# A change to a kernel

A Trainium2 kernel in raw Bass. Each change is traced through the code before it is run; then its result is given, and at the end why.

## The inputs

The reference program's inputs, by name, type and shape:

~~~text
x: float32 [2, 512, 512]
ctx_768: float32 [2, 8192, 384]
L0_xattn_Wq: float32 [512, 512]
L0_xattn_bq: float32 [512]
L0_xattn_Wk: float32 [384, 512]
L0_xattn_bk: float32 [512]
L0_xattn_Wv: float32 [384, 512]
L0_xattn_bv: float32 [512]
L0_xattn_W1: float32 [512, 1024]
L0_xattn_b1: float32 [1024]
L0_xattn_W2: float32 [1024, 512]
L0_xattn_b2: float32 [512]
L0_attn_ln1_g: float32 [512]
L0_attn_ln1_b: float32 [512]
L0_attn_ln2_g: float32 [512]
L0_attn_ln2_b: float32 [512]
L0_attn_rms_w: float32 [512]
L0_attn_in_proj_w: float32 [512, 1024]
L0_attn_conv_w: float32 [512, 4]
L0_attn_conv_b: float32 [512]
L0_attn_x_proj_w: float32 [512, 96]
L0_attn_dt_proj_w: float32 [64, 512]
L0_attn_dt_proj_b: float32 [512]
L0_attn_A_log: float32 [512, 16]
L0_attn_D_param: float32 [512]
L0_attn_out_proj_w: float32 [512, 512]
L0_attn_ffn_w1: float32 [512, 2048]
L0_attn_ffn_b1: float32 [2048]
L0_attn_ffn_w2: float32 [2048, 512]
L0_attn_ffn_b2: float32 [512]
L0_ffn_W_fc: float32 [2048, 512]
L0_ffn_b_fc: float32 [2048]
L0_ffn_A_fc: float32 [16, 512]
L0_ffn_B_fc: float32 [2048, 16]
L0_ffn_W_proj: float32 [512, 2048]
L0_ffn_b_proj: float32 [512]
L0_ffn_A_proj: float32 [16, 2048]
L0_ffn_B_proj: float32 [512, 16]
~~~

## The kernel

This version passes the check below. Parts that the changes do not touch are left out, as marked.

~~~python
from contextlib import ExitStack
import numpy as np
import concourse.bass as bass
from concourse import mybir
P = 128
F32 = mybir.dt.float32
F32R = mybir.dt.float32r
ALU = mybir.AluOpType
ACT = mybir.ActivationFunctionType
AX = mybir.AxisListType
NB = 2
NTOK = 512
NT = NTOK // P
D = 512
KD = D // P
SEQ = 8192
CD = 384
KC = CD // P
NH = 16
HD = D // NH
HG = P // HD
NG = NH // HG
CH = 1024
NCH = SEQ // CH
MT = CH // P
# ... lines 26 to 29 left out
VE = 2 * HE
F1 = 2 * D
F2 = 4 * D
NS = 16
RK = 64
TAPS = 4
# ... lines 36 to 55 stand in the diff
LEAD_SIDE = [(kind, g, i) for kind, g in (("K", 0), ("V", 0), ("V", 1), ("K", 1)) for i in range(2)]
LEAD_BANKS = O_BANK, SIDE_BANK
def slot_of(u):
    return 1 if u == PAIRS - 1 else u % P_SLOTS
def slot_age(u):
    return next(d for d in range(1, PAIRS) if slot_of((u - d) % PAIRS) == slot_of(u))
PV_CREDIT = 4
def step_units(last):
# ... lines 64 to 103 stand in the diff
S_ALL = KD * S_PER
BC_PARTS = 4
STAGES = [("ln_q_T", NT), ("q", KD), ("att_T", NT), ("xw1", F1 // P), ("xw2", NT), ("rms_T", NT),
          ("xz", 2 * KD), ("dbc", 1), ("dt", KD), ("ssm", KD), ("mix_out", NT), ("ln2_T", NT),
          ("ffn1", F2 // P), ("ffn2", NT), ("ln3_T", NT), ("lora1", 1), ("fc", F2 // P), ("lora2", 1),
# ... lines 109 to 122 left out
def emit(nc, t_in, out, stop=None):
    with ExitStack() as ctx:
        def sem(name):
            return ctx.enter_context(nc.semaphore(name))
        def sb(name, shape, dt=F32, c=ctx):
            return c.enter_context(nc.sbuf_tensor(name, shape, dt))
        wfc_q = nc.dram_tensor("wfc_q", (P, KD * F2), F32, kind="Internal").ap()
        wproj_q = nc.dram_tensor("wproj_q", (P, KD * F2), F32, kind="Internal").ap()
        bc_rows = nc.dram_tensor("bc_rows", (2 * NS * NTOK,), F32, kind="Internal").ap()
        s_ident = sem("s_ident")
        s_eps = sem("s_eps")
# ... lines 134 to 140 stand in the diff
        s_qstored = [sem(f"s_qstored{i}") for i in range(2)]
        s_vch = sem("s_vch")
        s_pre = sem("s_pre")
        s_carry = sem("s_carry")
        s_bar = sem("s_bar")
        s_x = sem("s_x")
# ... lines 147 to 150 left out
        s_free = [sem(f"s_free{i}") for i in range(8)]
        s_norm = sem("s_norm")
        s_qsplit = sem("s_qsplit")
# ... lines 154 to 160 stand in the diff
        s_sfree = sem("s_sfree")
        s_kvh = sem("s_kvh")
        s_ks = [sem(f"s_ks{g}") for g in range(NG)]
        s_fin = sem("s_fin")
        s_dm = sem("s_dm")
        s_nm = sem("s_nm")
        s_mrow = [sem(f"s_mrow{g}") for g in range(NG)]
# ... lines 168 to 195 left out
        ps = ctx.enter_context(nc.psum_tensor("ps", [P, 8, 512], F32))
        ident = sb("ident", [P, P])
        Wk = sb("Wk", [P, KC, D])
        Wv = sb("Wv", [P, KC, D])
        cols = sb("cols", [P, 96])
        stats = sb("stats", [P, NT, 6])
        mv = sb("mv", [P, NT, 2])
        std = sb("std", [P, NT])
# ... lines 204 to 209 stand in the diff
                     ("dt_b", KD), ("Dp", KD), ("ffn_b1", F2 // P), ("b_fc", F2 // P), ("eps", 1)):
            COL[n] = (at, k)
            at += k
        def col(n, i=0):
            return cols[:, COL[n][0] + i:COL[n][0] + i + 1]
# ... lines 215 to 222 stand in the diff
        Oacc = sb("Oacc", [P, NH * NT, HE], c=att)
        m_run = sb("m_run", [P, NH * NT], c=att)
        qscope = ExitStack()
# ... lines 226 to 229 left out
        QH = sb("QH", [P, KD, NTOK], F32R, qscope)
        QL = sb("QL", [P, KD, NTOK], F32R, qscope)
        qscope.close()
        ks = sb("ks", [P, NH, CH], F32R, att)
        KH = sb("KH", [P, CH], F32R, att)
        KL = sb("KL", [P, CH], F32R, att)
        cT = sb("cT", [P, KC, CH], c=att)
        V = sb("V", [P, NG, MT * HG, VE], F32R, att)
# ... lines 238 to 248 left out
        nm = sb("nm", [P, HG * NT], c=att)
        al = sb("al", [P, HG * NT], c=att)
        Th = sb("Th", [HG * NT, P], F32R, att)
        Tl = sb("Tl", [HG * NT, P], F32R, att)
# ... lines 253 to 272 left out
        BC = sb("BC", [P, 2, NS, NTOK], c=mscope)
# ... lines 274 to 296 left out
        def carry(eng):
            eng.sem_inc(s_carry)
        def barrier(eng, b, n):
            carry(eng)
            eng.drain().then_inc(s_bar, 1)
            eng.wait_ge(s_bar, b * (5 * N_BARRIERS) + 5 * (n + 1))
            carry(eng)
        def unit_ready(eng, b, w):
            eng.wait_ge(s_ready[w % 8], b * READY_USES[w % 8] + READY_AT[w])
        def unit_free(eng, b, w):
            eng.wait_ge(s_free[w % 8], b * DENSE_USES[w % 8] + (w // 8 + 1))
        def unit_emptied(eng, b, w):
            eng.wait_ge(s_free[w % 8], b * DENSE_USES[w % 8] + (w // 8 + 2))
        class Place:
            def __init__(self, b, c, last):
                self.b, self.last = b, last
                self.k = b * NCH + c
                self.steps, self.tail = LAST if last else BODY
                self.pos = LAST_POS if last else BODY_POS
                self.base = [b * ALL_N[q] + (c * BODY_N[q] + LEAD_N[q]) for q in range(2)]
                self.groups = b * (NCH * NG) + c * NG
                self.heads = b * (NCH * NH) + c * NH
            def work(self, x):
                return self.base[0] + (self.pos[0][x] + 1)
# ... lines 321 to 334 stand in the diff
            def __init__(self, b):
                super().__init__(b, 0, False)
                self.pos, self.base = LEAD_POS, [b * n for n in ALL_N]
        def chunks(eng, b, run):
            with eng.Fori(0, NCH - 1) as c:
                run(Place(b, c, False))
# ... lines 341 to 358 stand in the diff
                             ).then_inc(s_x, 16)
                sp.dma_start(Wq[:], t_in["Wq"].rearrange("(k p) n -> p k n", p=P)).then_inc(s_wq, 16)
                for g in range(NG):
                    unit_emptied(sp, b, UNIT["q"] + g)
                for j in range(HG):
                    hi = QH[j * HD:(j + 1) * HD, :, :].bitcast(F32)
                    lo = QL[j * HD:(j + 1) * HD, :, :].bitcast(F32)
                    for r, src in enumerate((hi, hi, lo)):
# ... lines 367 to 372 stand in the diff
                    for j in range(HG):
                        hi = KH[j * HD:(j + 1) * HD, :].bitcast(F32)
                        lo = KL[j * HD:(j + 1) * HD, :].bitcast(F32)
                        for r, src in enumerate((hi, lo, hi)):
# ... lines 377 to 391 stand in the diff
                def chunk(at, c):
                    for g in range(NG):
# ... lines 394 to 403 stand in the diff
                barrier(sp, b, 2)
                sp.dma_start(m1b[:], t_in["m1b"]).then_inc(s_w["m1b"], 16)
                sp.dma_start(xw1[:], t_in["W1"].rearrange("(k p) n -> p k n", p=P)).then_inc(s_w["w1"], 16)
                sp.dma_start(xw2[:], t_in["W2"].rearrange("(k p) n -> p k n", p=P)).then_inc(s_w["w2"], 16)
                sp.dma_start(x_res[:], t_in["x"][bass.ds(b, 1)].rearrange("b (t p) d -> p (b t) d", p=P)
                             ).then_inc(s_xr, 16)
                sp.dma_start(w_in[:], t_in["in_proj"].rearrange("(k p) n -> p k n", p=P)).then_inc(s_w["in"], 16)
                sp.dma_start(w_x[:], t_in["x_proj"].rearrange("(k p) n -> p k n", p=P)).then_inc(s_w["m2s"], 16)
                sp.dma_start(w_dt[:], t_in["dt_proj"]).then_inc(s_w["m2s"], 16)
                barrier(sp, b, 3)
                unit_ready(sp, b, UNIT["xz"] + 2 * KD - 1)
                sp.dma_start(w_out, t_in["out_proj"].rearrange("(k p) n -> p k n", p=P)).then_inc(s_w["outp"], 16)
# ... lines 416 to 419 left out
                for i in range(BC_PARTS):
                    n = NS // BC_PARTS * NTOK
                    for a in range(2):
                        src = bc_rows[a * NS * NTOK + i * n:a * NS * NTOK + (i + 1) * n]
                        dst = BC[:, a, i * NS // BC_PARTS:(i + 1) * NS // BC_PARTS, :]
# ... lines 425 to 427 left out
                sp.dma_start(m3b[:], t_in["m3b"]).then_inc(s_w["m3b"], 16)
                sp.dma_start(wA[:].rearrange("p (k n) -> p k n", k=KD),
                             t_in["ffn_w1"].rearrange("(k p) n -> p k n", p=P)).then_inc(s_w["f1"], 16)
                sp.dma_start(wB[:].rearrange("p (k n) -> p k n", k=F2 // P),
                             t_in["ffn_w2"].rearrange("(k p) n -> p k n", p=P)).then_inc(s_w["f2"], 16)
                barrier(sp, b, 4)
                for name, dst in (("A_fcT", lAf), ("A_projT", lAp)):
                    sp.dma_start(dst[:], t_in[name].rearrange("(k p) n -> p k n", p=P)).then_inc(s_w["fc"], 16)
                for name, dst in (("B_fcT", lBf), ("B_projT", lBp)):
                    sp.dma_start(dst[:], t_in[name]).then_inc(s_w["fc"], 16)
# ... lines 438 to 447 left out
        def _(pool):
            pool.memset(ident[:], 0.0).then_inc(s_ident, 1)
            pool.wait_ge(s_ident, 1)
            pool.affine_select(out=ident[:], in_=ident[:], compare_op=ALU.not_equal, fill=1.0, base=0,
                               pattern=[[-1, P]], channel_multiplier=1).then_inc(s_ident, 1)
            for i in range(2):
# ... lines 454 to 459 stand in the diff
                pool.wait_ge(s_zero, b + 1)
                barrier(pool, b, 1)
                constants = [(V[:, :, :, HD:HE], 1.0), (V[:, :, :, VE - 1:VE], 0.0)]
                constants += [(ks[3 * HD:SROWS, g * HG:(g + 1) * HG, :], 1.0) for g in range(NG)]
                for i, (dst, value) in enumerate(constants):
                    pool.memset(dst.bitcast(F32), value).then_inc(s_ones, 1)
                    pool.wait_ge(s_ones, b * (2 + NG) + (i + 1))
                    carry(pool)
                def rescale(at, of, g):
                    pool.wait_ge(s_alpha, at.groups + (of + 1))
                    r = slice(g * HG * NT, (g + 1) * HG * NT)
                    pool.tensor_tensor(Oacc[:, r, :], Oacc[:, r, :],
                                       al[:].unsqueeze(2).broadcast_to([P, HG * NT, HE]),
                                       ALU.mult).then_inc(s_resc, 1)
                    pool.wait_ge(s_resc, at.groups + (of + 1))
                def low_halves(at, u):
                    pool.wait_ge(s_hi, at.k * PAIRS + (u + 1))
# ... lines 477 to 480 left out
                def add_out(at, x):
                    pool.wait_ge(s_wfree, at.work(x) + WORK_BANKS)
                    h = x[1]
                    r = slice(h * NT, (h + 1) * NT)
                    pool.tensor_tensor(Oacc[:, r, :], Oacc[:, r, :],
                                       osum[:, h % 2, :].rearrange("p (t e) -> p t e", t=NT),
                                       ALU.add).then_inc(s_oacc, 1)
                def chunk(at):
                    for u in range(PAIRS):
                        if u > 0:
                            low_halves(at, u - 1)
# ... lines 492 to 500 stand in the diff
                rescale(LeadIn(b), 0, 0)
                carry(pool)
                chunks(pool, b, chunk)
                barrier(pool, b, 2)
                barrier(pool, b, 3)
                for i in range(S_ALL):
                    e, q = divmod(i, S_PER)
# ... lines 508 to 513 left out
                    pool.tensor_tensor(bx[:, i % S_SLOTS, :, :], BC[:, 0, S_STEP * q:S_STEP * (q + 1), :],
                                       dx[:, e, :].unsqueeze(1).broadcast_to([P, S_STEP, NTOK]),
                                       ALU.mult).then_inc(s_bx, 1)
                barrier(pool, b, 4)
# ... lines 518 to 524 stand in the diff
                dve.wait_ge(s_free[i], 1)
            dve.memset(stats[:, 0, 0:1], 0.0).then_inc(s_wfree, WORK_BANKS)
            dve.wait_ge(s_wfree, WORK_BANKS)
# ... lines 528 to 553 stand in the diff
                def link(ins):
                    n[0] += 1
                    ins.then_inc(s_vch, 1)
                    dve.wait_ge(s_vch, b * VCH_PER + n[0])
                def empties(ins, w):
                    ins.then_inc(s_free[w % 8], 1)
                    unit_emptied(dve, b, w)
                roots = [0]
                def layernorm(t, src, dst, gain=None, shift=None, rms=False, signal=None):
# ... lines 563 to 567 left out
                    if rms:
                        link(dve.tensor_tensor(var, mean, mean, ALU.mult))
                        dve.tensor_tensor(var, variance, var, ALU.add).then_inc(s_var, 1)
                    else:
                        dve.tensor_scalar(var, variance, 0.0, None, ALU.add).then_inc(s_var, 1)
# ... lines 573 to 575 left out
                    if rms:
                        last = dve.scalar_tensor_tensor(dst[:, t, :], src[:, t, :], root, gain, ALU.mult,
                                                        ALU.mult)
                    else:
                        last = dve.tensor_scalar(dst[:, t, :], src[:, t, :], mean, root, ALU.subtract,
                                                 ALU.mult)
                        if gain is not None:
                            link(last)
                            link(dve.tensor_tensor(dst[:, t, :], dst[:, t, :], gain, ALU.mult))
                            last = dve.tensor_tensor(dst[:, t, :], dst[:, t, :], shift, ALU.add)
                    if signal is not None:
                        last.then_inc(signal, 1)
                    else:
                        link(last)
                def turned(stage, dst):
                    for t in range(NT):
                        unit_ready(dve, b, UNIT[stage] + t)
# ... lines 593 to 598 stand in the diff
                for t in range(NT):
                    layernorm(t, xin, xq, signal=s_norm)
                turned("ln_q_T", xqT)
                for g in range(KD):
                    w = UNIT["q"] + g
                    unit_ready(dve, b, w)
                    dve.tensor_scalar(QH[:, g, :], bank(w), col("bq", g), None, ALU.add
                                      ).then_inc(s_qsplit, 1)
                    dve.wait_ge(s_qsplit, b * NG + (g + 1))
                    dve.scalar_tensor_tensor(QL[:, g, :], bank(w), col("bq", g), QH[:, g, :].bitcast(F32),
                                             ALU.add, ALU.subtract).then_inc(s_free[w % 8], 1)
                barrier(dve, b, 1)
                def empty_side(at, x):
                    dve.wait_ge(s_side, at.side(x))
                    src = ps[:, at.side_bank(x), :]
                    if x[0] == "K":
                        if x[1] > 0:
                            keys_stacked(dve, at, x[1] - 1)
                        part = slice(x[2] * 512, (x[2] + 1) * 512)
                        dve.tensor_scalar(KH[:, part], src, col("bk", x[1] % NG), None, ALU.add
                                          ).then_inc(s_kvh, 1)
                        dve.wait_ge(s_kvh, kv_count(at, x))
# ... lines 621 to 639 stand in the diff
                    return at.groups * 4 + (4 * x[1] + 2 * (x[0] == "V") + x[2] + 1)
                def empty(at, x):
                    dve.wait_ge(s_work, at.work(x))
                    src = at.work_bank(x)
                    if x[0] == "A":
                        t, i = divmod(x[2], BLK)
                        dve.tensor_reduce(pm[:, x[1] % HG * NT + t, i:i + 1], src, AX.X, ALU.max
# ... lines 647 to 652 stand in the diff
                        dve.tensor_reduce(osum[:, x[1] % 2, :].rearrange("p (t e) -> p t e", t=NT),
                                          src[:, 0:NT * VE].rearrange("p (t a e) -> p t e a", t=NT, a=2),
                                          AX.X, ALU.add).then_inc(s_wfree, 1)
                def new_max(at, x):
                    of = x[1] // HG
                    n_fin = (at.groups + of) * 3
                    def fin_link(ins, i):
                        ins.then_inc(s_fin, 1)
# ... lines 661 to 663 left out
                    dve.wait_ge(s_wfree, at.work(x) + WORK_BANKS)
                    fin_link(dve.tensor_reduce(mc[:], pm[:], AX.X, ALU.max), 1)
                    fin_link(dve.tensor_tensor(mn[:], mc[:], m_run[:, r], ALU.max), 2)
                    dve.tensor_scalar(nm[:], mn[:], -1.0, None, ALU.mult).then_inc(s_nm, 1)
                    dve.tensor_tensor(dm[:], m_run[:, r], mn[:], ALU.subtract).then_inc(s_dm, 1)
                    dve.wait_ge(s_dm, at.groups + (of + 1))
                    fin_link(dve.tensor_copy(m_run[:, r], mn[:]), 3)
                def low_halves(at, u):
                    dve.wait_ge(s_hi, at.k * PAIRS + (u + 1))
                    i = slot_of(u)
                    dve.tensor_tensor(pl[:, i, LO_POOL:], pf[:, i, LO_POOL:],
                                      ph[:, i, LO_POOL:].bitcast(F32), ALU.subtract
# ... lines 676 to 698 stand in the diff
                dve.wait_ge(s_w["m1b"], b * 16 + 16)
                link(dve.reciprocal(m_run[:].unsqueeze(2), Oacc[:, :, HD:HE]))
                for t in range(NT):
                    o = Oacc[:].rearrange("p (h t) e -> p h t e", t=NT)[:, :, t, 0:HD]
                    r = m_run[:].rearrange("p (h t) -> p h t", t=NT)[:, :, t:t + 1]
                    link(dve.tensor_tensor(tn[:, t, :].rearrange("p (h d) -> p h d", h=NH), o,
                                           r.broadcast_to([P, NH, HD]), ALU.mult))
                    dve.tensor_tensor(tn[:, t, :], tn[:, t, :], m1b[:, 4, :], ALU.add).then_inc(s_norm, 1)
# ... lines 707 to 719 left out
                for f in range(KD):
# ... lines 721 to 725 left out
                    for j in range(1, TAPS):
                        last = dve.scalar_tensor_tensor(xc[:, f, :], xip[:, f, 1 + j:1 + j + NTOK],
# ... lines 728 to 731 left out
                    last.then_inc(s_conv, 1)
# ... lines 733 to 744 left out
                def gate(e):
# ... lines 746 to 749 left out
                    dve.tensor_tensor(zs[:, e, :], zs[:, e, :], xc[:, e, :], ALU.mult).then_inc(s_y, 1)
                for i in range(S_ALL):
# ... lines 752 to 757 left out
                    for s in range(S_STEP):
                        last = dve.tensor_tensor_scan(bx[:, slot, s, :], dA[:, slot, s, :],
                                                      bx[:, slot, s, :], 0.0, ALU.mult, ALU.add)
                    last.then_inc(s_scan, 1)
                    dve.wait_ge(s_scan, b * S_ALL + (i + 1))
                    dve.tensor_tensor(bx[:, slot, :, :], bx[:, slot, :, :],
                                      BC[:, 1, S_STEP * q:S_STEP * (q + 1), :], ALU.mult).then_inc(s_hc, 1)
# ... lines 765 to 789 left out
                for t in range(NT):
# ... lines 791 to 793 left out
                    dve.tensor_tensor(tn[:, t, :], tn[:, t, :], m3b[:, 3, :], ALU.add).then_inc(s_fin_out, 1)
# ... lines 795 to 797 left out
        def _(act):
            act.wait_ge(s_small, 64)
# ... lines 800 to 804 left out
            with act.Fori(0, NB) as b:
# ... lines 806 to 816 left out
                def shrink(at, of):
                    act.wait_ge(s_dm, at.groups + (of + 1))
                    act.activation(al[:], dm[:], ACT.Exp, scale=SCALE).then_inc(s_alpha, 1)
                def take_out(at, h):
                    act.wait_ge(s_pv, at.k * PAIRS + (PV_CREDIT + 4 * (h + 1)))
                    act.copy(ot[:, h % 2, :], ps[0:VE, O_BANK, :]).then_inc(s_ot, 1)
                def chunk(at):
                    for u in range(PAIRS):
                        act.wait_ge(s_sb, at.k * PAIRS + (u + 1))
                        act.wait_ge(s_pv, at.k * PAIRS + (u + 1 + PV_CREDIT - slot_age(u)))
                        i = slot_of(u)
                        bank_at = SB_BANK + 2 * (u % 2)
                        act.activation(pf[:, i, :].rearrange("p (a n) -> p a n", a=2),
                                       ps[:, bank_at:bank_at + 2, :], ACT.Exp, scale=SCALE
                                       ).then_inc(s_exp, 1)
                        if u % 4 == 1 and u > 4:
# ... lines 833 to 841 stand in the diff
                barrier(act, b, 2)
                for f in range(F1 // P):
# ... lines 844 to 846 left out
                for t in range(NT):
                    for _ in range(3):
# ... lines 849 to 866 left out
                for i in range(S_ALL):
# ... lines 868 to 872 left out
                    for s in range(S_STEP):
                        n = S_STEP * q + s
                        last = act.activation(dA[:, i % S_SLOTS, s, :], delta[:, e, :], ACT.Exp,
                                              scale=negA[:, e, n:n + 1])
                    last.then_inc(s_dA, 1)
# ... lines 878 to 892 left out
        def _(pe):
            pe.wait_ge(s_ident, 2)
            pe.wait_ge(s_small, 64)
            pe.drain().then_inc(s_pv, PV_CREDIT)
            with pe.Fori(0, NB) as b:
                tiles = [0]
                def turn(stage, src, base):
                    for t in range(NT):
                        w = UNIT[stage] + t
                        pe.wait_ge(s_norm, b * NORM_PER + (base + t + 1))
                        unit_free(pe, b, w)
                        for f in range(KD):
                            last = pe.transpose(bank(w)[:, f * P:(f + 1) * P], src[:, t, f * P:(f + 1) * P],
                                                ident[:])
                        last.then_inc(s_ready[w % 8], 1)
                def turned(base):
                    unit_emptied(pe, b, base + NT - 1)
                def product(w, pairs):
                    unit_free(pe, b, w)
                    for i, (lhsT, rhs) in enumerate(pairs):
                        m = lhsT.free_size()
                        last = pe.matmul(bank(w)[0:m, 0:rhs.free_size()], lhsT, rhs, start=(i == 0),
                                         stop=(i == len(pairs) - 1))
                    last.then_inc(s_ready[w % 8], 1)
                barrier(pe, b, 0)
                turn("ln_q_T", xq, 0)
                turned(UNIT["ln_q_T"])
                pe.wait_ge(s_wq, b * 16 + 16)
# ... lines 921 to 951 stand in the diff
                    if x[0] == "A":
                        h = x[1] % NH
                        t, i = divmod(x[2], BLK)
                        if h % HG == 0 and x[2] == 0:
# ... lines 956 to 961 stand in the diff
                            last = pe.transpose(dst[:, t * VE:(t + 1) * VE],
                                                ot[:, x[1] % 2, t * P:(t + 1) * P], ident[0:VE, 0:VE])
                    last.then_inc(s_work, 1)
                def scores(at, u):
                    h, j = divmod(u, MT // 2)
                    if j == 0 and h % HG == 0:
                        pe.wait_ge(s_mrow[h // HG], at.k * 32 + 32)
                    pe.wait_ge(s_exp, at.k * PAIRS + (u + 1))
                    for i in range(2):
                        m = 2 * j + i
                        last = pe.matmul(ps[:, SB_BANK + 2 * (u % 2) + i, :],
                                         ks[0:SROWS, h, m * P:(m + 1) * P], qs[0:SROWS, h, :],
                                         start=True, stop=True)
                    last.then_inc(s_sb, 1)
                def values(at, u):
# ... lines 977 to 979 left out
                    pe.wait_ge(s_hi, at.k * PAIRS + (u + 1))
                    pe.wait_ge(s_lo_pool, at.k * PAIRS + (u + 1))
                    pe.wait_ge(s_lo_dve, at.k * PAIRS + (u + 1))
                    for i in range(2):
                        for p in (ph, pl):
                            last = pe.matmul(ps[0:VE, O_BANK, :],
                                             V[:, h // HG, (2 * j + i) * HG + h % HG, :],
                                             p[:, slot_of(u), i * NTOK:(i + 1) * NTOK],
                                             start=(j == 0 and i == 0 and p is ph),
                                             stop=(j == MT // 2 - 1 and i == 1 and p is pl))
# ... lines 990 to 1022 stand in the diff
                barrier(pe, b, 2)
                turn("att_T", tn, NT)
# ... lines 1025 to 1044 left out
                for i in range(S_ALL):
# ... lines 1046 to 1050 left out
                    for s in range(S_STEP):
                        last = pe.matmul(bank(w), ident[:], bx[:, i % S_SLOTS, s, :], start=(q == 0 and s == 0),
                                         stop=(q == S_PER - 1 and s == S_STEP - 1))
                    last.then_inc(s_ysum, 1)
# ... lines 1055 to 1089 left out
def kernel(**inputs):
# ... lines 1091 to 1121 left out
    arrays, t_in = {}, {}
    for name, a in data.items():
        a = _np.ascontiguousarray(a)
        arrays[f"in_{name}"] = a
        t_in[name] = nc.dram_tensor(f"in_{name}", a.shape, _mybir.dt.from_np(a.dtype), kind="ExternalInput").ap()
# ... lines 1127 to 1130 left out
~~~

## The check

Each version is built for the chip and then run in the instruction-level simulator with its race detector on. The run must end, and the outputs must be finite and agree with the reference within bounds. A version can fail by a data race, a semaphore race, a deadlock, NaN or inf, wrong values, a read of memory that it has not written, or a refusal by the build. The simulator fills memory that was never written with NaN and refuses most reads of bytes that still belong to an earlier tile.

## Change 1, to the kernel above

~~~diff
--- before.py
+++ after.py
@@ -36,20 +36,23 @@
 LR = 16
 LORA_SCALE = 2.0
 QMAX = 127.0
+Q_PARTS = 4
+Q_POOL = 2560
 MAGIC = float(3 << 22)
 LOWEST = -3.0e38
 EPS = 1e-5
 PAIRS = NH * MT // 2
 SPG = PAIRS // NG
 A_UNITS = NT * BLK
-A_AHEAD = SPG + 5
+A_AHEAD = SPG + 4
 LO_POOL = 640
 WORK_BANKS = 2
 SB_BANK = 2
 O_BANK = 6
 SIDE_BANK = 7
-SIDE_AT = {0: ("K", 0), KC: ("K", 1), 2 * KC: ("V", 0), 3 * KC: ("V", 1)}
+SIDE_UNITS = [("K", 0), ("K", 1), ("V", 0), ("V", 1)]
 SIDE_AHEAD = 2
+PIECES = 2 * KC
 M_STEP = 13
 P_SLOTS = 3
 T_LAG = 8
@@ -64,40 +67,38 @@
     steps = []
     for u in range(PAIRS):
         g, j = divmod(u, SPG)
-        before, after, side, rows = [], [], None, None
-        of = g + SIDE_AHEAD
-        if j < 4 * KC and (not last or of < NG):
-            kind, i = SIDE_AT[j // KC * KC]
-            side = ((kind, of, i), j % KC)
-        if j == M_STEP and (not last or g + 1 < NG):
-            rows = ("M", g + 1, 0)
+        before, after, side = [], [], None
+        if not last or g + SIDE_AHEAD < NG:
+            n = len(SIDE_UNITS) * PIECES
+            lo, hi = n * j // SPG, n * (j + 1) // SPG
+            kind, i = SIDE_UNITS[lo // PIECES]
+            side = ((kind, g + SIDE_AHEAD, i), range(lo % PIECES, lo % PIECES + hi - lo))
         n = 2 * (u + A_AHEAD)
         for where, m in ((before, n), (after, n + 1)):
             if not last or m < NH * A_UNITS:
                 where.append(("A", m // A_UNITS, m % A_UNITS))
         if u % 4 == 0 and u >= T_LAG:
             before.append(("T", (u - T_LAG) // 4, 0))
-        steps.append((before, after, side, rows))
+        if j == M_STEP and (not last or g + 1 < NG):
+            before.append(("M", g + 1, 0))
+        steps.append((before, after, side))
     tail = [("T", NH - 2, 0), ("T", NH - 1, 0)]
     return steps, tail
+def ends(side):
+    return side[0] if side and side[1][-1] == PIECES - 1 else None
 def positions(steps, tail):
-    work = [x for before, after, _, _ in steps for x in before + after] + tail
-    side = []
-    for _, _, part, rows in steps:
-        if rows:
-            side.append(rows)
-        if part and part[1] == KC - 1:
-            side.append(part[0])
+    work = [x for before, after, _ in steps for x in before + after] + tail
+    side = [ends(part) for _, _, part in steps if ends(part)]
     return {x: i for i, x in enumerate(work)}, {x: i for i, x in enumerate(side)}
 LEAD_A = [("A", n // A_UNITS, n % A_UNITS) for n in range(2 * A_AHEAD)]
-LEAD_IN = (LEAD_SIDE[:6] + LEAD_A[:4] + LEAD_SIDE[6:7] + LEAD_A[4:8] + LEAD_SIDE[7:]
-           + LEAD_A[8:HG * A_UNITS + 4] + [("M", 0, 0)] + LEAD_A[HG * A_UNITS + 4:])
+LEAD_WORK = LEAD_A[:HG * A_UNITS + 4] + [("M", 0, 0)] + LEAD_A[HG * A_UNITS + 4:]
+LEAD_IN = LEAD_SIDE[:6] + LEAD_WORK[:4] + LEAD_SIDE[6:7] + LEAD_WORK[4:8] + LEAD_SIDE[7:] + LEAD_WORK[8:]
 BODY, LAST = step_units(False), step_units(True)
-LEAD_POS = {x: i for i, x in enumerate(LEAD_A)}, {x: i for i, x in enumerate(LEAD_SIDE + [("M", 0, 0)])}
+LEAD_POS = {x: i for i, x in enumerate(LEAD_WORK)}, {x: i for i, x in enumerate(LEAD_SIDE)}
 BODY_POS, LAST_POS = positions(*BODY), positions(*LAST)
 LEAD_N, BODY_N, LAST_N = ([len(q) for q in p] for p in (LEAD_POS, BODY_POS, LAST_POS))
 ALL_N = [LEAD_N[q] + (NCH - 1) * BODY_N[q] + LAST_N[q] for q in range(2)]
-assert LEAD_N[0] % WORK_BANKS == 0 and BODY_N[0] % WORK_BANKS == 0 and ALL_N[0] % WORK_BANKS == 0
+assert BODY_N[0] % WORK_BANKS == 0 and ALL_N[0] % WORK_BANKS == 0
 S_STEP = 2
 S_SLOTS = 4
 S_PER = NS // S_STEP
@@ -134,7 +135,9 @@
         s_negA = sem("s_negA")
         s_mhalf = sem("s_mhalf")
         s_small = sem("s_small")
-        s_qw = [sem(f"s_qw{i}") for i in range(2)]
+        s_qw = [[sem(f"s_qw{i}{j}") for j in range(Q_PARTS)] for i in range(2)]
+        s_scaled = sem("s_scaled")
+        s_qdiff = sem("s_qdiff")
         s_absmax = sem("s_absmax")
         s_allmax = sem("s_allmax")
         s_quant = sem("s_quant")
@@ -154,7 +157,7 @@
         s_qs = sem("s_qs")
         s_ones = sem("s_ones")
         s_zero = sem("s_zero")
-        s_ctx = sem("s_ctx")
+        s_ctx = [sem(f"s_ctx{i}") for i in range(2)]
         s_work = sem("s_work")
         s_wfree = sem("s_wfree")
         s_side = sem("s_side")
@@ -204,6 +207,7 @@
         msq = sb("msq", [P, NT])
         negA = sb("negA", [P, KD, NS])
         qstat = sb("qstat", [P, 2, 4])
+        qmax = sb("qmax", [P, Q_PARTS])
         COL = {}
         at = 0
         for n, k in (("bq", KD), ("bk", KD), ("b1", F1 // P), ("conv_w", KD * TAPS), ("conv_b", KD),
@@ -215,8 +219,9 @@
         def bank(w):
             return ps[:, w % 8, :]
         quant = ExitStack()
+        qt = [sb(f"qt{i}", [P, KD * F2], c=quant) for i in range(2)]
+        spare = sb("spare", [P, KD * F2], c=quant)
         qw = [sb(f"qw{i}", [P, KD * F2], c=quant) for i in range(2)]
-        qt = [sb(f"qt{i}", [P, KD * F2], c=quant) for i in range(2)]
         quant.close()
         att = ExitStack()
         qs = sb("qs", [P, NH, NTOK], F32R, att)
@@ -321,14 +326,13 @@
             def side(self, x):
                 return self.base[1] + (self.pos[1][x] + 1)
             def side_bank(self, x):
-                lead = self.pos is LEAD_POS and x[0] != "M"
-                return LEAD_BANKS[self.pos[1][x] % 2] if lead else SIDE_BANK
+                return LEAD_BANKS[self.pos[1][x] % 2] if self.pos is LEAD_POS else SIDE_BANK
             def side_free(self, eng, x):
                 w = self.pos[1][x]
-                eng.wait_ge(s_sfree, self.base[1] + (w if self.pos is LEAD_POS and 0 < w < len(LEAD_SIDE)
-                                                     else w + 1))
+                eng.wait_ge(s_sfree, self.base[1] + (w if self.pos is LEAD_POS and w > 0 else w + 1))
             def work_bank(self, x):
-                return ps[:, self.pos[0][x] % WORK_BANKS, :]
+                lead = 0 if self.pos is LEAD_POS else LEAD_N[0]
+                return ps[:, (lead + self.pos[0][x]) % WORK_BANKS, :]
         def keys_stacked(eng, at, g):
             eng.wait_ge(s_ks[g % NG], (at.k + (g // NG + 1)) * (48 * HG))
         class LeadIn(Place):
@@ -341,18 +345,20 @@
             run(Place(b, NCH - 1, True))
         @block.sync
         def _(sp):
+            n = KD * F2 // Q_PARTS
+            for i, name in enumerate(("W_fcT", "W_projT")):
+                k = t_in[name].shape[0] // P // Q_PARTS
+                src = t_in[name].rearrange("(k p) n -> p k n", p=P)
+                for part in range(Q_PARTS):
+                    sp.dma_start(qw[i][:, part * n:(part + 1) * n].rearrange("p (k n) -> p k n", k=k),
+                                 src[:, part * k:(part + 1) * k, :]).then_inc(s_qw[i][part], 16)
             for name, dst in (("Wk", Wk[:]), ("Wv", Wv[:])):
                 sp.dma_start(dst, t_in[name].rearrange("(k p) n -> p k n", p=P)).then_inc(s_small, 16)
             sp.dma_start(cols[:, 0:COL["eps"][0]], t_in["cols"]).then_inc(s_small, 16)
             sp.dma_start(negA[:], t_in["A_log"].rearrange("(k p) n -> p k n", p=P)).then_inc(s_small, 16)
-            for i, name in enumerate(("W_fcT", "W_projT")):
-                sp.dma_start(qw[i][:].rearrange("p (k n) -> p k n", k=t_in[name].shape[0] // P),
-                             t_in[name].rearrange("(k p) n -> p k n", p=P)).then_inc(s_qw[i], 16)
             for i, dst in enumerate((wfc_q, wproj_q)):
-                sp.wait_ge(s_quant, i + 1)
+                sp.wait_ge(s_quant, 2 * (i + 1))
                 sp.dma_start(dst, qw[i][:]).then_inc(s_qstored[i], 16)
-            for i in range(2):
-                sp.wait_ge(s_qstored[i], 16)
             with sp.Fori(0, NB) as b:
                 barrier(sp, b, 0)
                 sp.dma_start(xin[:], t_in["x"][bass.ds(b, 1)].rearrange("b (t p) d -> p (b t) d", p=P)
@@ -367,6 +373,8 @@
                         dst = qs[r * HD:(r + 1) * HD, :, :].rearrange("p (g j) n -> p g j n", j=HG)
                         sp.dma_start(dst[:, :, j, :].bitcast(F32), src).then_inc(s_qs, 16)
                 sp.wait_ge(s_qs, b * (16 * 3 * HG) + 16 * 3 * HG)
+                for i in range(2):
+                    sp.wait_ge(s_qstored[i], 16)
                 barrier(sp, b, 1)
                 def stack_keys(at, g, x):
                     sp.wait_ge(s_sfree, at.side(x) + 1)
@@ -377,15 +385,17 @@
                             sp.dma_start(ks[r * HD:(r + 1) * HD, g * HG + j, :].bitcast(F32), src
                                          ).then_inc(s_ks[g], 16)
                 def max_rows(at, g, x):
-                    sp.wait_ge(s_sfree, at.side(x) + 1)
+                    sp.wait_ge(s_wfree, at.work(x) + WORK_BANKS)
                     for r, src in enumerate((Th, Tl)):
                         sp.dma_start(qs[3 * HD + r:3 * HD + r + 1, g * HG:(g + 1) * HG, :]
                                      .rearrange("o j n -> o (j n)").bitcast(F32), src[:].bitcast(F32)
                                      ).then_inc(s_mrow[g], 16)
-                def load_context(c):
-                    sp.dma_start(cT[:], t_in["ctxT"][bass.ds(b, 1), :, bass.ds(c * CH, CH)]
-                                 .rearrange("b (k p) m -> p (b k) m", p=P)).then_inc(s_ctx, 16)
-                load_context(0)
+                def load_context(c, i):
+                    half = slice(i * CH // 2, (i + 1) * CH // 2)
+                    sp.dma_start(cT[:, :, half], t_in["ctxT"][bass.ds(b, 1), :, bass.ds(c * CH + i * (CH // 2), CH // 2)]
+                                 .rearrange("b (k p) m -> p (b k) m", p=P)).then_inc(s_ctx[i], 16)
+                for i in range(2):
+                    load_context(0, i)
                 for g in range(2):
                     stack_keys(LeadIn(b), g, ("K", g, 1))
                 max_rows(LeadIn(b), 0, ("M", 0, 0))
@@ -394,10 +404,13 @@
                         if not at.last or g + 2 < NG:
                             stack_keys(at, (g + 2) % NG, ("K", g + 2, 1))
                         if g == 1 and not at.last:
-                            sp.wait_ge(s_side, at.side(("V", 3, 1)))
-                            load_context(c + 1)
+                            sp.wait_ge(s_side, at.side(("V", 3, 0)))
+                            load_context(c + 1, 0)
                         if not at.last or g + 1 < NG:
                             max_rows(at, (g + 1) % NG, ("M", g + 1, 0))
+                        if g == 1 and not at.last:
+                            sp.wait_ge(s_side, at.side(("V", 3, 1)))
+                            load_context(c + 1, 1)
                 with sp.Fori(0, NCH - 1) as c:
                     chunk(Place(b, c, False), c)
                 chunk(Place(b, NCH - 1, True), NCH - 1)
@@ -454,6 +467,12 @@
                 pool.wait_ge(s_absmax, i + 1)
                 pool.partition_all_reduce(qstat[:, i, 1:2], qstat[:, i, 0:1], P,
                                           bass.bass_isa.ReduceOp.max).then_inc(s_allmax, 1)
+            for i in range(2):
+                w, t = qw[i][:, KD * F2 - Q_POOL:], qt[i][:, KD * F2 - Q_POOL:]
+                pool.wait_ge(s_scaled, i + 1)
+                pool.tensor_tensor(t, t, w, ALU.subtract).then_inc(s_qdiff, 1)
+                pool.wait_ge(s_qdiff, i + 1)
+                pool.tensor_tensor(w, w, t, ALU.add).then_inc(s_quant, 1)
             with pool.Fori(0, NB) as b:
                 barrier(pool, b, 0)
                 pool.memset(Oacc[:], 0.0).then_inc(s_zero, 1)
@@ -492,9 +511,9 @@
                         for x in at.steps[u][0]:
                             if x[0] == "T":
                                 add_out(at, x)
-                        rows = at.steps[u - 1][3] if u > 0 else None
-                        if rows:
-                            rescale(at, rows[1], rows[1] % NG)
+                        for x in at.steps[u - 1][0] if u > 0 else []:
+                            if x[0] == "M":
+                                rescale(at, x[1], x[1] % NG)
                     low_halves(at, PAIRS - 1)
                     for x in at.tail:
                         add_out(at, x)
@@ -518,7 +537,6 @@
                 barrier(pool, b, 5)
         @block.vector
         def _(dve):
-            dve.wait_ge(s_small, 64)
             dve.memset(cols[:, COL["eps"][0]:COL["eps"][0] + 1], EPS).then_inc(s_eps, 1)
             for i in range(8):
                 dve.memset(stats[:, 0, 0:1], 0.0).then_inc(s_free[i], 1)
@@ -528,26 +546,32 @@
             dve.memset(stats[:, 0, 0:1], 0.0).then_inc(s_sfree, 1)
             dve.wait_ge(s_sfree, 1)
             pre = 0
+            def step(ins):
+                nonlocal pre
+                ins.then_inc(s_pre, 1)
+                pre += 1
+                dve.wait_ge(s_pre, pre)
             for i in range(2):
-                dve.wait_ge(s_qw[i], 16)
-                dve.tensor_reduce(qstat[:, i, 0:1], qw[i][:], AX.X, ALU.max,
-                                  apply_absolute_value=True).then_inc(s_absmax, 1)
+                n = KD * F2 // Q_PARTS
+                for part in range(Q_PARTS):
+                    dve.wait_ge(s_qw[i][part], 16)
+                    last = dve.tensor_reduce(qmax[:, part:part + 1], qw[i][:, part * n:(part + 1) * n], AX.X,
+                                             ALU.max, apply_absolute_value=True)
+                step(last)
+                dve.tensor_reduce(qstat[:, i, 0:1], qmax[:], AX.X, ALU.max).then_inc(s_absmax, 1)
+                dve.wait_ge(s_absmax, i + 1)
             for i in range(2):
                 dve.wait_ge(s_allmax, i + 1)
                 w, t = qw[i][:], qt[i][:]
                 inv, scl = qstat[:, i, 3:4], qstat[:, i, 2:3]
-                todo = [
-                    lambda: dve.tensor_scalar(scl, qstat[:, i, 1:2], 1.0 / QMAX, None, ALU.mult),
-                    lambda: dve.reciprocal(inv, scl),
-                    lambda: dve.tensor_scalar(t, w, inv, MAGIC, ALU.mult, ALU.add),
-                    lambda: dve.tensor_scalar(t, t, MAGIC, QMAX, ALU.subtract, ALU.min),
-                    lambda: dve.tensor_scalar(t, t, -QMAX - 1.0, scl, ALU.max, ALU.mult),
-                    lambda: dve.tensor_tensor(t, t, w, ALU.subtract),
-                ]
-                for f in todo:
-                    f().then_inc(s_pre, 1)
-                    pre += 1
-                    dve.wait_ge(s_pre, pre)
+                step(dve.tensor_scalar(scl, qstat[:, i, 1:2], 1.0 / QMAX, None, ALU.mult))
+                step(dve.reciprocal(inv, scl))
+                step(dve.tensor_scalar(t, w, inv, MAGIC, ALU.mult, ALU.add))
+                step(dve.tensor_scalar(t, t, MAGIC, QMAX, ALU.subtract, ALU.min))
+                dve.tensor_scalar(t, t, -QMAX - 1.0, scl, ALU.max, ALU.mult).then_inc(s_scaled, 1)
+                dve.wait_ge(s_scaled, i + 1)
+                w, t = qw[i][:, 0:KD * F2 - Q_POOL], qt[i][:, 0:KD * F2 - Q_POOL]
+                step(dve.tensor_tensor(t, t, w, ALU.subtract))
                 dve.tensor_tensor(w, w, t, ALU.add).then_inc(s_quant, 1)
             with dve.Fori(0, NB) as b:
                 n = [0]
@@ -593,6 +617,7 @@
                         w = UNIT[stage] + t
                         empties(dve.tensor_copy(dst[:, :, t * P:(t + 1) * P],
                                                 bank(w).rearrange("p (k n) -> p k n", k=KD)), w)
+                dve.wait_ge(s_small, 64)
                 barrier(dve, b, 0)
                 dve.memset(m_run[:], LOWEST)
                 dve.wait_ge(s_x, b * 16 + 16)
@@ -621,19 +646,13 @@
                         dve.scalar_tensor_tensor(KL[:, part], src, col("bk", x[1] % NG),
                                                  KH[:, part].bitcast(F32), ALU.add, ALU.subtract
                                                  ).then_inc(s_sfree, 1)
-                    elif x[0] == "V":
+                    else:
                         v = V[:, x[1] % NG, x[2] * 16:(x[2] + 1) * 16, :]
                         src = src.rearrange("p (m d) -> p m d", d=HD)
                         dve.tensor_copy(v[:, :, 0:HD], src).then_inc(s_kvh, 1)
                         dve.wait_ge(s_kvh, kv_count(at, x))
                         dve.tensor_tensor(v[:, :, HE:HE + HD], src, v[:, :, 0:HD].bitcast(F32),
                                           ALU.subtract).then_inc(s_sfree, 1)
-                    else:
-                        rows = src[0:HG * NT, 0:P]
-                        dve.tensor_copy(Th[:], rows).then_inc(s_mhalf, 1)
-                        dve.wait_ge(s_mhalf, at.groups + (x[1] + 1))
-                        dve.tensor_tensor(Tl[:], rows, Th[:].bitcast(F32), ALU.subtract
-                                          ).then_inc(s_sfree, 1)
                 def kv_count(at, x):
                     if x in LEAD_SIDE and at.pos is LEAD_POS:
                         return at.groups * 4 + (LEAD_SIDE.index(x) + 1)
@@ -647,6 +666,12 @@
                                           ).then_inc(s_wfree, 1)
                         if x[1] % HG == HG - 1 and x[2] == A_UNITS - 1:
                             new_max(at, x)
+                    elif x[0] == "M":
+                        rows = src[0:HG * NT, 0:P]
+                        dve.tensor_copy(Th[:], rows).then_inc(s_mhalf, 1)
+                        dve.wait_ge(s_mhalf, at.groups + (x[1] + 1))
+                        dve.tensor_tensor(Tl[:], rows, Th[:].bitcast(F32), ALU.subtract
+                                          ).then_inc(s_wfree, 1)
                     else:
                         if x[1] >= 2:
                             dve.wait_ge(s_oacc, at.heads + (x[1] - 1))
@@ -676,23 +701,22 @@
                                       ).then_inc(s_lo_dve, 1)
                 def chunk(at):
                     for u in range(PAIRS):
-                        before, after, _, rows = at.steps[u]
-                        side = at.steps[u - 1][2] if u > 0 else None
-                        if side and side[1] == KC - 1:
-                            empty_side(at, side[0])
+                        before, after, _ = at.steps[u]
+                        if u > 0 and ends(at.steps[u - 1][2]):
+                            empty_side(at, ends(at.steps[u - 1][2]))
                         for x in before:
                             empty(at, x)
                         if u > 0:
                             low_halves(at, u - 1)
-                        if rows:
-                            empty_side(at, rows)
                         for x in after:
                             empty(at, x)
+                    if ends(at.steps[PAIRS - 1][2]):
+                        empty_side(at, ends(at.steps[PAIRS - 1][2]))
                     low_halves(at, PAIRS - 1)
                     for x in at.tail:
                         empty(at, x)
                 for x in LEAD_IN:
-                    (empty if x[0] == "A" else empty_side)(LeadIn(b), x)
+                    (empty_side if x in LEAD_SIDE else empty)(LeadIn(b), x)
                 carry(dve)
                 chunks(dve, b, chunk)
                 barrier(dve, b, 2)
@@ -833,9 +857,9 @@
                             take_out(at, (u - 5) // 4)
                         act.wait_ge(s_exp, at.k * PAIRS + (u + 3))
                         act.copy(ph[:, i, :], pf[:, i, :]).then_inc(s_hi, 1)
-                        rows = at.steps[u][3]
-                        if rows:
-                            shrink(at, rows[1])
+                        for x in at.steps[u][0]:
+                            if x[0] == "M":
+                                shrink(at, x[1])
                     take_out(at, NH - 1)
                 shrink(LeadIn(b), 0)
                 chunks(act, b, chunk)
@@ -921,31 +945,31 @@
                 for g in range(KD):
                     product(UNIT["q"] + g, [(Wq[:, f, g * P:(g + 1) * P], xqT[:, f, :]) for f in range(KD)])
                 barrier(pe, b, 1)
-                def fill_side(at, x, parts):
+                def fill_side(at, x, pieces):
                     dst = ps[:, at.side_bank(x), :]
                     g, i = x[1] % NG, x[2]
-                    if parts[0] == 0:
+                    if pieces[0] == 0:
                         at.side_free(pe, x)
-                        if x[0] == "K" and i == 0:
-                            pe.wait_ge(s_ctx, (at.k + (x[1] // NG + 1)) * 16)
-                    if x[0] == "K":
-                        for f in parts:
-                            last = pe.matmul(dst, Wk[:, f, g * P:(g + 1) * P],
-                                             cT[:, f, i * 512:(i + 1) * 512], start=(f == 0),
-                                             stop=(f == KC - 1))
-                    else:
-                        for k in range(4 * parts[0], 4 * parts[-1] + 4):
-                            m, f = divmod(k, KC)
-                            n = 4 * i + m
-                            last = pe.matmul(dst[:, m * P:(m + 1) * P], cT[:, f, n * P:(n + 1) * P],
-                                             Wv[:, f, g * P:(g + 1) * P], start=(f == 0),
-                                             stop=(f == KC - 1))
-                    if parts[-1] == KC - 1:
+                        if x[0] == "K":
+                            pe.wait_ge(s_ctx[i], (at.k + (x[1] // NG + 1)) * 16)
+                        elif at.pos is LEAD_POS:
+                            pe.wait_ge(s_ctx[i], (at.k + 1) * 16)
+                    for n in pieces:
+                        if x[0] == "K":
+                            half, f = divmod(n, KC)
+                            part = slice(half * 256, (half + 1) * 256)
+                            last = pe.matmul(dst[:, part], Wk[:, f, g * P:(g + 1) * P],
+                                             cT[:, f, i * 512 + half * 256:i * 512 + (half + 1) * 256],
+                                             start=(f == 0), stop=(f == KC - 1))
+                        else:
+                            for k in range(2 * n, 2 * n + 2):
+                                m, f = divmod(k, KC)
+                                tokens = slice((4 * i + m) * P, (4 * i + m + 1) * P)
+                                last = pe.matmul(dst[:, m * P:(m + 1) * P], cT[:, f, tokens],
+                                                 Wv[:, f, g * P:(g + 1) * P], start=(f == 0),
+                                                 stop=(f == KC - 1))
+                    if pieces[-1] == PIECES - 1:
                         last.then_inc(s_side, 1)
-                def turn_maxima(at, x):
-                    at.side_free(pe, x)
-                    pe.wait_ge(s_nm, at.groups + (x[1] + 1))
-                    pe.transpose(ps[0:HG * NT, SIDE_BANK, 0:P], nm[:], ident[:]).then_inc(s_side, 1)
                 def fill(at, x):
                     pe.wait_ge(s_wfree, at.work(x))
                     dst = at.work_bank(x)
@@ -956,6 +980,9 @@
                             keys_stacked(pe, at, x[1] // HG)
                         last = pe.matmul(dst, qs[0:3 * HD, h, t * P:(t + 1) * P],
                                          ks[0:3 * HD, h, i * 512:(i + 1) * 512], start=True, stop=True)
+                    elif x[0] == "M":
+                        pe.wait_ge(s_nm, at.groups + (x[1] + 1))
+                        last = pe.transpose(dst[0:HG * NT, 0:P], nm[:], ident[:])
                     else:
                         pe.wait_ge(s_ot, at.heads + (x[1] + 1))
                         for t in range(NT):
@@ -990,33 +1017,29 @@
                     last.then_inc(s_pv, 1)
                 def chunk(at):
                     for u in range(PAIRS):
-                        before, after, side, rows = at.steps[u]
-                        if rows:
-                            turn_maxima(at, rows)
+                        before, after, side = at.steps[u]
                         for x in before:
                             if x[0] == "A":
                                 fill(at, x)
                         scores(at, u)
                         for x in before:
-                            if x[0] == "T":
+                            if x[0] != "A":
                                 fill(at, x)
                         if u >= 2:
                             values(at, u - 2)
                         for x in after:
                             fill(at, x)
                         if side:
-                            fill_side(at, side[0], [side[1]])
+                            fill_side(at, *side)
                     values(at, PAIRS - 2)
                     values(at, PAIRS - 1)
                     for x in at.tail:
                         fill(at, x)
                 for x in LEAD_IN:
-                    if x[0] == "A":
+                    if x in LEAD_SIDE:
+                        fill_side(LeadIn(b), x, range(PIECES))
+                    else:
                         fill(LeadIn(b), x)
-                    elif x[0] == "M":
-                        turn_maxima(LeadIn(b), x)
-                    else:
-                        fill_side(LeadIn(b), x, range(KC))
                 pe.wait_ge(s_ones, b * (2 + NG) + (2 + NG))
                 carry(pe)
                 chunks(pe, b, chunk)
~~~

### Trace

1. Hunks in order.
- Constants: adds `Q_PARTS`, `Q_POOL`, `SIDE_UNITS`, `PIECES`; `A_AHEAD` becomes `SPG + 4`.
- `step_units`, `positions`, LEAD tables: side work is spread over all 16 steps of a group; `("M",..)` joins the work queue.
- Semaphores: `s_qw` 2x4, `s_scaled`, `s_qdiff`, `s_ctx` x2.
- SBUF: `qmax`; the quant scope is ordered qt0, qt1, spare, qw0, qw1.
- `Place`: `side_bank`, `side_free`, `work_bank` parity.
- SP: part loads, `s_quant` threshold 2(i+1), `s_qstored` wait moved before barrier 1, context in halves, M rows wait on `s_wfree`.
- Pool: subtracts and adds the last 2560 columns of the quantised weights; rescale is found from M.
- DVE: `s_small` wait moved, partial maxima, quantisation split, M emptied in `empty`, side units emptied one step later.
- ACT: shrink is found from M.
- PE: `fill_side` by pieces, M in `fill`.

2. Queue sizes. PAIRS = 64, SPG = 16, A_AHEAD = 20, and A_UNITS = 8 if the unprinted BLK is 2. LEAD_WORK is 40 + 1 = 41. Body is 128 A + 16 T + 4 M = 148. Last is 88 A + 16 T + 3 M = 107. ALL is 41 + 7*148 + 107 = 1184. Both asserted values are even. The lead length is odd, so a body unit needs a parity shift; `(lead + self.pos[0][x]) % WORK_BANKS` supplies 41. `fill` waits `at.work(x)` = w + 1 on a semaphore starting at 2, so unit w-2 is emptied first. It had the same bank.

3. Do PE and DVE walk the queue alike? At u = 13 `before` is [A, M], with no T because 13 % 4 = 1. PE fills A, issues scores, then fills M; DVE empties A, then M. At u = 8 the pair is A, T. The orders agree.

4. Is M ready? Group g+1 ends at A number 32g+63, which is `after` at u = 16g+11. `new_max` runs there on DVE, and M is filled at 16g+13. In the lead the last unit of group 0 is 31 and M is at index 36. In the last chunk M(3) at u = 45 follows unit 127 at u = 43. No cycle. The next write of `nm` comes after DVE's `s_work` wait for the earlier M, so the transpose has read it.

5. Th/Tl: could DVE overwrite them during SP's row DMA? PE scores of the next group wait `s_mrow[h // HG]`, and the next M is filled later in PE order. Its `s_work` increment releases DVE. `max_rows` waits `at.work(x) + WORK_BANKS`, which is exactly M's own `s_wfree` increment.

6. Side pieces. 24*j//16 gives 0,1,3,4,6,7,9,10,12,13,15,16,18,19,21,22,24. Boundaries 6, 12, 18 fall at j = 4, 8, 12, so no step straddles two units. Units end at j = 3, 7, 11, 15. K's half 1 with `start=(f == 0)` clears the bank's written bits only after half 0 is complete, and the Trainium skill's PSUM page says data stays. V has k = 0..11, with m rising group by group, never two groups open. Each unit is emptied at u+1, with the final one after the loop; PE's next unit waits w+1.

7. Lead banks. Lead side unit w > 0 waits base + w, which means unit w-2 emptied, alternating banks 6 and 7. The first `values` writes bank 6 after `s_lo_dve`, whose increment follows DVE's whole lead. Closed.

8. Keys. K(g+2,1) ends at 16g+7 and is emptied at 16g+8. The first A of group g+2 is number 32g+64, at u = 16g+12. SP's order is stack K, half 0, M rows, half 1. At g = 1 those events occur at u = 24, 27, 29, 31, so SP never waits behind a later event. Scores at 32 need rows issued before SP's V(3,1) wait.

9. Context halves. V(3,0) is the last reader of tokens 0..511, since K(3,*) precedes it. SP waits `s_side` for V(3,0) before overwriting half 0 and for V(3,1) before half 1. K(4,0) waits `s_ctx[0]` at (k+2)*16, K(4,1) waits `s_ctx[1]`. One load per semaphore is in flight.

10. Late `s_qstored` wait: does batch 0 overwrite qw while the store reads it? qt0, qt1 and spare take 96 KiB below qw. In the attention scope qs (32 KiB), Oacc and m_run (near 9 KiB if HE is 33), then the qscope buffers with QH and QL fall in the same range; lines 226-229 are unprinted, but four 8 KiB buffers would end near 89 KiB. ks and V are written after barrier 1, and SP waits both stores before it. Writers of qt finish before barrier 0's drains.

11. Moved `s_small`: the eps memset now runs beside the cols DMA, but the DMA covers `cols[:, 0:COL["eps"][0]]`. The bytes are disjoint.

12. Partial maxima. Four reduces of 2048 columns each wait their own `s_qw[i][part]`. `step(last)` waits the last one, and VectorE is strict FIFO, so qmax is complete. `s_absmax` is waited before reuse. W_fcT gives k = 1, W_projT k = 4, both 2048 columns.

13. Split quantisation. DVE scales all 8192 columns and increments `s_scaled`. Pool takes columns 5632..8191, DVE 0..5631, disjoint. Both operations are SBUF fp32, legal on GpSimd.

14. Who increments `s_quant`? DVE: `dve.tensor_tensor(w, w, t, ALU.add).then_inc(s_quant, 1)`; Pool: `pool.tensor_tensor(w, w, t, ALU.add).then_inc(s_quant, 1)`. Call them D0, D1, P0, P1. SP first waits `sp.wait_ge(s_quant, 2 * (i + 1))` = 2, meaning D0 and P0.

15. Can another pair supply the 2? After D0, DVE starts i = 1 and waits `s_allmax` >= 2, its `s_pre` counts and `s_scaled` >= 2. Pool issued both all-reduces before its quantisation loop, and `s_scaled` is raised by DVE alone. Nothing on DVE before D1 waits P0 or `s_qdiff`. So D0 + D1 also gives 2, and SP may store qw[0] while Pool is still adding into its last 2560 columns. P1 is harmless: it follows P0 on Pool.

16. Does timing hide it? D1 lies behind several passes over 8192 columns, against two Pool passes over 2560, so P0 normally lands first and values would come out right. That is an expectation of duration, not an order. The second wait, 4, needs all four increments and is sound.

17. Compare other shared counters. `s_bar` advances only when all five engines arrive. `s_lo_pool` and `s_lo_dve` are kept apart. `s_quant` has neither protection.

18. Weighing. The queues, banks and context halves close. The fault left is `s_quant`: the wait for 2 can be met by D0 + D1 instead of D0 + P0. It is met in the opening section, before any batch. The unordered qw[0] store is the same fault seen as data, but its root is a wait that different increments can satisfy. The forecast is a semaphore race; a pass remains possible if the detector follows only the increments that actually arrived.

Verdict before the run: it fails with a semaphore race (chance of passing: 20 in 100).

### Result

The version failed with a semaphore race.

~~~text
SemaphoreRace: DVE (I-1442) increments semaphore 117:s_quant from 3 to 4 and is not ordered after SP (I-65)'s wait for it >= 2, which can be met by Pool (I-432) (incremented it to 1) and also by this update: on hardware the wait may pass after either.
~~~

## Trying a fix

Step 15 found this fault: SP's wait for 2 means D0 and P0, but the message's DVE update from 3 to 4 is D1, which can join D0 before P0. Each matrix needs its own `s_quant` semaphore, counting just its DVE and Pool adds.

~~~diff
--- before.py
+++ after.py
@@ -141,5 +141,5 @@
         s_absmax = sem("s_absmax")
         s_allmax = sem("s_allmax")
-        s_quant = sem("s_quant")
+        s_quant = [sem(f"s_quant{i}") for i in range(2)]
         s_qstored = [sem(f"s_qstored{i}") for i in range(2)]
         s_vch = sem("s_vch")
@@ -358,5 +358,5 @@
             sp.dma_start(negA[:], t_in["A_log"].rearrange("(k p) n -> p k n", p=P)).then_inc(s_small, 16)
             for i, dst in enumerate((wfc_q, wproj_q)):
-                sp.wait_ge(s_quant, 2 * (i + 1))
+                sp.wait_ge(s_quant[i], 2)
                 sp.dma_start(dst, qw[i][:]).then_inc(s_qstored[i], 16)
             with sp.Fori(0, NB) as b:
@@ -473,5 +473,5 @@
                 pool.tensor_tensor(t, t, w, ALU.subtract).then_inc(s_qdiff, 1)
                 pool.wait_ge(s_qdiff, i + 1)
-                pool.tensor_tensor(w, w, t, ALU.add).then_inc(s_quant, 1)
+                pool.tensor_tensor(w, w, t, ALU.add).then_inc(s_quant[i], 1)
             with pool.Fori(0, NB) as b:
                 barrier(pool, b, 0)
@@ -573,5 +573,5 @@
                 w, t = qw[i][:, 0:KD * F2 - Q_POOL], qt[i][:, 0:KD * F2 - Q_POOL]
                 step(dve.tensor_tensor(t, t, w, ALU.subtract))
-                dve.tensor_tensor(w, w, t, ALU.add).then_inc(s_quant, 1)
+                dve.tensor_tensor(w, w, t, ALU.add).then_inc(s_quant[i], 1)
             with dve.Fori(0, NB) as b:
                 n = [0]
~~~

Each semaphore now receives exactly two increments, one from DVE and one from Pool, and SP waits for both, so no other update can meet the wait. One more semaphore is allocated, which likely fits. The first failure came before any batch, so the late `s_qstored` wait, the M units in the work queue and the context halves are still untried; a hidden fault there is the main risk. Chance of passing: 74 in 100.

The patched version passed the check.

The pass confirms that giving each weight its own counter cures the fault: both adds of that weight are needed, and nothing else raises its counter. The patched version was not run on a chip. The four edits were tested together. The patch gives up no overlap and no part of the change, and costs one more semaphore. The forecast's worry about a later hidden fault did not come true in this check.

## Why change 1 failed

For a wait for at least a count, an increment that the wait did not count is safe if it is ordered after the wait or after the increments that were counted. DVE's second increment follows DVE's first, but neither Pool's first nor SP's wait. Before the change DVE alone raised `s_quant`, in its own order, and that protected the wait.

A chip is exposed too. If Pool lags, `sp.dma_start(dst, qw[i][:])` may copy `qw[0]` before Pool finishes its last 2560 columns. The code has no wait against that order. Only DVE's longer path stands against it, and this was not run on a chip.

The trace in hindsight. The forecast of a semaphore race was right. Steps 14 and 15 decided it and hold.

In step 1, "side units emptied one step later" is not new: the old loop also read `at.steps[u - 1][2]`, and only the emptying after the loop was added. Step 17 misstates `s_bar`: each engine raises it by 1 on arrival, and it is the wait in `barrier` that passes only when all five have arrived. One reason in step 15 is incomplete: "P1 is harmless: it follows P0 on Pool" excludes only a missing P0. A missing D0 is excluded because Pool waits `s_scaled` at 2, raised by a DVE instruction queued after D0.

Recounted: column 5632 holds, and so do 41, 148, 107 and 1184 if `BLK` is 2. Steps 2 and 10 rested partly on unprinted values (`BLK`, `HE`, lines 226-229).

The failing run bears out step 16's expectation that Pool's first add lands before DVE's second. It also closes step 18's "a pass remains possible", because the checker weighs increments that could have met the wait. The patched version's pass agrees with the trace that the queues, banks and context halves close, as far as this check tests them.

To carry over. When more than one engine or queue raises a counter, test at each threshold that is waited for whether an increment outside the count can replace a missing one. It cannot if it is ordered after the wait, or after the increments that the wait counts. If it is ordered after neither and can replace a missing one, the count does not show that the intended work is finished.
